# Reordering the transposes of the next block's input against the reciprocal spreads and value projections in the pipelined attention stage

A Trainium2 kernel in raw Bass, reviewed for correctness before it was run.

## The reference

~~~python
import numpy as np
import jax
import jax.numpy as jnp
def _softmax(x, axis=-1):
    return jax.nn.softmax(x, axis=axis)
def _gelu(x):
    return jax.nn.gelu(x, approximate=True)
def _silu(x):
    return jax.nn.silu(x)
def _sigmoid(x):
    return jax.nn.sigmoid(x)
def _layernorm(x, axis=-1, eps=1e-05):
    m = jnp.mean(x, axis=axis, keepdims=True)
    v = jnp.var(x, axis=axis, keepdims=True)
    return (x - m) / jnp.sqrt(v + eps)
def _scatter_add(tgt, idx, src, axis=0):
    return tgt.at[idx].add(src)
def _segment_sum(src, seg, n):
    return jax.ops.segment_sum(src, seg, n)
kernel_name = 'mk_seq_preln_d1_jaxref_r2_430cbf'
def setup_inputs(seed: int=0):
    np.random.seed(seed)
    _w = jnp.asarray
    def _L0_attn_setup():
        import jax, jax.numpy as jnp
        import numpy as np
        B, T, D, H = (4, 1024, 512, 16)
        HD = D // H
        EPS = 1e-06
        def _phi(x):
            return jax.nn.elu(x) + 1.0
        def _linear_attn(x, Wq, bq, Wk, bk, Wv, bv, Wo, bo):
            b, t, d = x.shape
            def proj(W, bias):
                y = x @ W.T + bias
                return y.reshape(b, t, H, HD).transpose(0, 2, 1, 3)
            qp = _phi(proj(Wq, bq))
            kp = _phi(proj(Wk, bk))
            v = proj(Wv, bv)
            q_tm = qp.transpose(2, 0, 1, 3)
            k_tm = kp.transpose(2, 0, 1, 3)
            v_tm = v.transpose(2, 0, 1, 3)
            kv0 = jnp.zeros((b, H, HD, HD), dtype=x.dtype)
            ks0 = jnp.zeros((b, H, HD), dtype=x.dtype)
            def step(carry, inp):
                kv, ksum = carry
                kt, vt, qt = inp
                kv = kv + jnp.einsum('bhd,bhe->bhde', kt, vt)
                ksum = ksum + kt
                num = jnp.einsum('bhd,bhde->bhe', qt, kv)
                den = jnp.einsum('bhd,bhd->bh', qt, ksum)[..., None] + EPS
                return ((kv, ksum), num / den)
            _, out_tm = jax.lax.scan(step, (kv0, ks0), (k_tm, v_tm, q_tm))
            out = out_tm.transpose(1, 0, 2, 3).reshape(b, t, d)
            return out @ Wo.T + bo
        key = jax.random.key(seed)
        ks = jax.random.split(key, 9)
        s = 1.0 / np.sqrt(D)
        return {'x': jax.random.normal(ks[0], (B, T, D), dtype=jnp.float32), 'Wq': jax.random.normal(ks[1], (D, D), dtype=jnp.float32) * s, 'bq': jnp.zeros((D,), dtype=jnp.float32), 'Wk': jax.random.normal(ks[2], (D, D), dtype=jnp.float32) * s, 'bk': jnp.zeros((D,), dtype=jnp.float32), 'Wv': jax.random.normal(ks[3], (D, D), dtype=jnp.float32) * s, 'bv': jnp.zeros((D,), dtype=jnp.float32), 'Wo': jax.random.normal(ks[4], (D, D), dtype=jnp.float32) * s, 'bo': jnp.zeros((D,), dtype=jnp.float32)}
    _L0_attn_in = _L0_attn_setup()
    def _L0_ffn_setup():
        import jax, jax.numpy as jnp
        import numpy as np
        CAPACITY_FACTOR = 1.25
        key = jax.random.key(seed)
        ks = jax.random.split(key, 6)
        B, S, H, E = (4, 2048, 512, 8)
        scale = 1.0 / np.sqrt(H)
        return {'tokens': jax.random.normal(ks[0], (B, S, H), dtype=jnp.float32), 'gate_w': jax.random.normal(ks[1], (E, H), dtype=jnp.float32) * scale, 'w1': jax.random.normal(ks[2], (E, H, H), dtype=jnp.float32) * scale, 'b1': jax.random.normal(ks[3], (E, H), dtype=jnp.float32) * 0.01, 'w2': jax.random.normal(ks[4], (E, H, H), dtype=jnp.float32) * scale, 'b2': jax.random.normal(ks[5], (E, H), dtype=jnp.float32) * 0.01}
    _L0_ffn_in = _L0_ffn_setup()
    _d = {'L0_attn_x': _L0_attn_in['x'], 'L0_attn_Wq': _L0_attn_in['Wq'], 'L0_attn_bq': _L0_attn_in['bq'], 'L0_attn_Wk': _L0_attn_in['Wk'], 'L0_attn_bk': _L0_attn_in['bk'], 'L0_attn_Wv': _L0_attn_in['Wv'], 'L0_attn_bv': _L0_attn_in['bv'], 'L0_attn_Wo': _L0_attn_in['Wo'], 'L0_attn_bo': _L0_attn_in['bo'], 'L0_ffn_gate_w': _L0_ffn_in['gate_w'], 'L0_ffn_w1': _L0_ffn_in['w1'], 'L0_ffn_b1': _L0_ffn_in['b1'], 'L0_ffn_w2': _L0_ffn_in['w2'], 'L0_ffn_b2': _L0_ffn_in['b2']}
    _x0 = _d['L0_attn_x']
    _d['L0_attn_x'] = jax.random.normal(jax.random.fold_in(jax.random.key(seed), 1), (16, 1024, 512), dtype=_x0.dtype)
    del _x0
    return _d
def reference(L0_attn_x, L0_attn_Wq, L0_attn_bq, L0_attn_Wk, L0_attn_bk, L0_attn_Wv, L0_attn_bv, L0_attn_Wo, L0_attn_bo, L0_ffn_gate_w, L0_ffn_w1, L0_ffn_b1, L0_ffn_w2, L0_ffn_b2):
    def _L0_attn_ref(x, Wq, bq, Wk, bk, Wv, bv, Wo, bo):
        import jax, jax.numpy as jnp
        import numpy as np
        B, T, D, H = (4, 1024, 512, 16)
        HD = D // H
        EPS = 1e-06
        def _phi(x):
            return jax.nn.elu(x) + 1.0
        def _linear_attn(x, Wq, bq, Wk, bk, Wv, bv, Wo, bo):
            b, t, d = x.shape
            def proj(W, bias):
                y = x @ W.T + bias
                return y.reshape(b, t, H, HD).transpose(0, 2, 1, 3)
            qp = _phi(proj(Wq, bq))
            kp = _phi(proj(Wk, bk))
            v = proj(Wv, bv)
            q_tm = qp.transpose(2, 0, 1, 3)
            k_tm = kp.transpose(2, 0, 1, 3)
            v_tm = v.transpose(2, 0, 1, 3)
            kv0 = jnp.zeros((b, H, HD, HD), dtype=x.dtype)
            ks0 = jnp.zeros((b, H, HD), dtype=x.dtype)
            def step(carry, inp):
                kv, ksum = carry
                kt, vt, qt = inp
                kv = kv + jnp.einsum('bhd,bhe->bhde', kt, vt)
                ksum = ksum + kt
                num = jnp.einsum('bhd,bhde->bhe', qt, kv)
                den = jnp.einsum('bhd,bhd->bh', qt, ksum)[..., None] + EPS
                return ((kv, ksum), num / den)
            _, out_tm = jax.lax.scan(step, (kv0, ks0), (k_tm, v_tm, q_tm))
            out = out_tm.transpose(1, 0, 2, 3).reshape(b, t, d)
            return out @ Wo.T + bo
        return _linear_attn(x, Wq, bq, Wk, bk, Wv, bv, Wo, bo)
    def _L0_ffn_ref(tokens, gate_w, w1, b1, w2, b2):
        import jax, jax.numpy as jnp
        import numpy as np
        CAPACITY_FACTOR = 1.25
        B, S, H = tokens.shape
        E = gate_w.shape[0]
        N = B * S
        cap = int(CAPACITY_FACTOR * N / E)
        x = tokens.reshape(N, H)
        probs = jax.nn.softmax(x @ gate_w.T, axis=-1)
        top2_w, top2_idx = jax.lax.top_k(probs, 2)
        a_e = top2_idx.reshape(-1)
        a_w = top2_w.reshape(-1)
        tok_id = jnp.arange(2 * N) // 2
        counts = jnp.bincount(a_e, length=E)
        keep = counts <= cap
        valid = keep[a_e]
        onehot = jax.nn.one_hot(a_e, E, dtype=jnp.int32)
        pos = jnp.take_along_axis(jnp.cumsum(onehot, axis=0) - 1, a_e[:, None], axis=1)[:, 0]
        p = jnp.where(valid, jnp.minimum(pos, cap - 1), cap)
        x_a = x[tok_id]
        buf = jnp.zeros((E, cap + 1, H), dtype=x.dtype).at[a_e, p].set(x_a)
        h = jax.nn.silu(jnp.einsum('ech,efh->ecf', buf, w1) + b1[:, None, :])
        y = jnp.einsum('ecf,egf->ecg', h, w2) + b2[:, None, :]
        contrib = y[a_e, p] * (a_w * valid.astype(x.dtype))[:, None]
        out = contrib.reshape(N, 2, H).sum(axis=1)
        return out.reshape(B, S, H)
    x = L0_attn_x
    x = x + _L0_attn_ref(_layernorm(x, axis=-1), L0_attn_Wq, L0_attn_bq, L0_attn_Wk, L0_attn_bk, L0_attn_Wv, L0_attn_bv, L0_attn_Wo, L0_attn_bo)
    x = x + _L0_ffn_ref(_layernorm(x, axis=-1), L0_ffn_gate_w, L0_ffn_w1, L0_ffn_b1, L0_ffn_w2, L0_ffn_b2)
    return x
_drawn_inputs = setup_inputs
def setup_inputs(seed=0):
    import zlib
    import numpy as np
    out = dict(_drawn_inputs(seed))
    spreads = {'L0_attn_bq': (0.0, 0.8),
     'L0_attn_bk': (0.0, 0.8),
     'L0_attn_bv': (0.0, 0.1),
     'L0_attn_bo': (0.0, 0.1)}
    factors = {'L0_attn_Wq': 8.0, 'L0_attn_Wk': 4.611}
    for name, (base, spread) in spreads.items():
        noise = np.random.default_rng([zlib.crc32(name.encode()), seed]).standard_normal(out[name].shape)
        drawn = base * np.exp(spread * noise) if base else spread * noise
        out[name] = jnp.asarray(drawn.astype(out[name].dtype))
    for name, factor in factors.items():
        out[name] = (out[name] * factor).astype(out[name].dtype)
    return out
~~~

## The kernel before

This version passed the check below.

Parts that the change does not touch are left out, as marked.

~~~python
from contextlib import ExitStack
import numpy as np
import concourse.bass as bass
import concourse.mybir as mybir
F32 = mybir.dt.float32
F32R = mybir.dt.float32r
I32 = mybir.dt.int32
ALU = mybir.AluOpType
ACT = mybir.ActivationFunctionType
AXX = mybir.AxisListType.X
P = 128
HEADS, HD = 16, 32
D = HEADS * HD
KD = D // P
HPG = P // HD
TPB = 4
BT = TPB * P
E = 8
EH = E // 2
DH = D // 2
HW = DH + EH
LN_EPS = 1e-5
DEN_EPS = 1e-6
CAPACITY_FACTOR = 1.25
CREDIT = 2
NBANK = 4
CHUNKS = {(0, 0): [("Q", 0)], (0, 1): [("K", 0)], (0, 2): [("Q", 1)],
          (1, 0): [("K", 1)], (1, 1): [("Q", 2)], (1, 2): [("K", 2)],
          (2, 0): [("Q", 3)], (2, 1): [("K", 3)], (2, 2): [("V", 0)],
          (3, 0): [("V", 1)], (3, 1): [("V", 2)], (3, 2): [("V", 3)]}
def ring_uses():
    uses = []
    for c in range(TPB):
        last = c == TPB - 1
        uses += [("DEN", 0)] * last + [("T", c)] + [("X", 0)] * last
        for n in range(3):
            if last and n == 1:
                uses += [("R", 0), ("R", 1)]
            for kind, j in CHUNKS[c, n]:
                uses += [(kind, j)] if kind != "V" else [("V", (j, 0)), ("V", (j, 1))]
            if last and n == 1:
                uses += [("X", 2), ("R", 2), ("R", 3)]
            elif last:
                uses += [("X", n + 1)]
        uses += [("O", (c, 0)), ("O", (c, 1))]
    return uses
USES = ring_uses()
BANK = {u: n % NBANK for n, u in enumerate(USES)}
def part_of(kind):
    return "attn" if kind in ("T", "O") else "turn" if kind == "X" else "proj"
def uses_of(parts):
    return [u for u in USES if part_of(u[0]) in parts]
def per_bank(parts):
    return [sum(BANK[u] == k for u in uses_of(parts)) for k in range(NBANK)]
ALL = ("attn", "proj", "turn")
class Step:
    def __init__(self, i, off, parts, base):
        self.i, self.off, self.parts, self.base = i, off, parts, base
    def has(self, part):
        return part in self.parts
    def lin(self, k, off, c=0):
        return self.i * (2 * k) + (k * off + c)
    def before(self, k):
        return self.base[k] if isinstance(self.i, int) else self.i * (2 * per_bank(ALL)[k]) + self.base[k]
    def use(self, u):
        k = BANK[u]
        rank = sum(BANK[v] == k for v in uses_of(self.parts)[:uses_of(self.parts).index(u)])
        n = self.base[k] + rank
        if isinstance(self.i, int):
            return k, n
        return k, self.i * (2 * per_bank(ALL)[k]) + n
class Sem:
    def __init__(self, handle, credit=0):
        self.handle, self.credit = handle, credit
def attention(nc, ctx, io, n_blocks, keepers):
    z_all, ident, ones = keepers["z_all"], keepers["ident"], keepers["ones"]
    x_t = io["x"].rearrange("(n p) d -> n p d", p=P)
    out_t = io["out"].rearrange("(n p) d -> n p d", p=P)
    def sb(name, shape, dt=F32):
        return ctx.enter_context(nc.sbuf_tensor(name, shape, dt))[:]
    def ps(name, shape):
        return ctx.enter_context(nc.psum_tensor(name, shape, F32))[:]
    def sem(name, credit=0):
        return Sem(ctx.enter_context(nc.semaphore(name)), credit)
    w_q = [sb(f"wq_{h}", [P, KD, D], F32R) for h in ("hi", "lo")]
    w_k = [sb(f"wk_{h}", [P, KD, D], F32R) for h in ("hi", "lo")]
    w_v = [sb(f"wv_{h}", [P, KD, 2, HW], F32R) for h in ("hi", "lo")]
    w_o = [sb(f"wo_{h}", [P, KD, 2, HW], F32R) for h in ("hi", "lo")]
    x_in = sb("x_in", [P, TPB, D])
    x_norm = sb("x_norm", [P, 2, D])
    xt = [sb(f"xt_{h}", [P, KD, BT], F32R) for h in ("hi", "lo")]
    q_raw = sb("q_raw", [P, KD, BT])
    q_div = sb("q_div", [P, KD, BT])
    q_diag = sb("q_diag", [P, 2, KD, HPG, P])
    k_t = sb("k_t", [P, 2, KD, BT])
    k_sum = sb("k_sum", [P, KD, BT])
    k_carry = sb("k_carry", [P, KD])
    e_tmp = sb("e_tmp", [P, 2, BT])
    v_tok = sb("v_tok", [P, TPB, D])
    k_tok = sb("k_tok", [P, D])
    s_mask = sb("s_mask", [P, 2, HPG, P])
    kv_diag = sb("kv_diag", [P, KD, P])
    o_t = [sb(f"o_{h}", [P, KD, P], F32R) for h in ("hi", "lo")]
    res = sb("res", [P, 2, D])
    den = sb("den", [P, BT])
    rden = [sb(f"rden_{h}", [P, BT], F32R) for h in ("hi", "lo")]
    causal = sb("causal", [P, P])
    diag_blocks = sb("diag_blocks", [P, P])
    head_cols = sb("head_cols", [P, HD])
    spread = sb("spread", [P, KD, P], F32R)
    bias = sb("bias", [P, 2, KD])
    bias_n = sb("bias_n", [P, 2, KD])
    bv_row = sb("bv_row", [P, D])
    bo_row = sb("bo_row", [P, D])
    bo_col = sb("bo_col", [P, KD])
    gw = sb("gw", [P, KD, E])
    gw_bo = sb("gw_bo", [P, KD, E])
    g_sum = sb("g_sum", [P, E])
    g_bo = sb("g_bo", [P, E])
    stats = sb("stats", [P, TPB, 6])
    mv0 = sb("mv0", [P, 2, TPB, 2])
    var0 = sb("var0", [P, 2, TPB])
    rstd0 = sb("rstd0", [P, 2, TPB])
    std0 = sb("std0", [P, TPB])
    stats1 = sb("stats1", [P, TPB, 6])
    mv1 = sb("mv1", [P, TPB, 2])
    var1 = sb("var1", [P, TPB])
    rstd1 = sb("rstd1", [P, TPB])
    gate_x = sb("gate_x", [P, 2, TPB, E])
    gate_o = sb("gate_o", [P, TPB, E])
    z_a = sb("z_a", [P, TPB, E])
    z_b = sb("z_b", [P, TPB, E])
    neg_half = sb("neg_half", [P, TPB])
    ring = ps("ring", [P, NBANK, 512])
    s_ps = ps("s_ps", [P, 2, HPG, P])
    num_ps = ps("num_ps", [P, KD, P])
    kv_ps = ps("kv_ps", [P, KD, P])
    def over(ap, n):
        ap = ap if len(ap.shape) == 3 else ap.unsqueeze(2)
        return ap.to_broadcast([ap.shape[0], ap.shape[1], n])
    def repeat(ap, n):
        return ap.unsqueeze(1).to_broadcast([ap.shape[0], n, ap.shape[1]])
    spread_f = e_tmp[:, 0].rearrange("p (g m) -> p g m", g=KD)
    stages = {"wq_t": q_raw, "wk_t": q_div, "wv_t": k_t[:, 0], "wo_t": k_t[:, 1],
              "wo": k_sum}
    w_load = {name: sem(f"load_{name}") for name in stages}
    small_load, pool_set, dve_set = sem("small_load"), sem("pool_set"), sem("dve_set")
    act_hi, pe_gate, dve_gate = sem("act_hi"), sem("pe_gate"), sem("dve_gate")
    splits = [("wq_t", w_q), ("wk_t", w_k), ("wv_t", w_v), ("wo_t", w_o)]
    N_SMALL = 7
    def halves(ap):
        return ap.rearrange("p k h w -> p (k h) w")[:, :, 0:DH]
    def gates_of(ap):
        return ap.rearrange("p k h w -> p (k h) w")[:, :, DH:HW]
    with nc.Block() as block:
        @block.sync
        def _(sp):
# ... lines 158 to 301 left out
    loops = (n_blocks - 2) // 2
    base_m1 = per_bank(("turn",))
    base_0 = [a + b for a, b in zip(base_m1, per_bank(("proj", "turn")))]
    def base_at(t):
        return [a + b * t for a, b in zip(base_0, per_bank(ALL))]
    def run(eng, body):
        body(Step(0, -2, ("turn",), [0] * NBANK))
        body(Step(0, -1, ("proj", "turn"), base_m1))
        with eng.Fori(0, loops) as i:
            body(Step(i, 0, ALL, base_at(0)))
# ... lines 312 to 327 left out
    def _(sp):
# ... lines 329 to 350 left out
        def body(st):
# ... lines 352 to 358 left out
            for c in range(TPB):
                last = c == TPB - 1
                nxt = (t + 1, 0) if last else (t, c + 1)
                if not last or st.has("proj"):
                    load_diag(st, *nxt)
                if c == 0 and st.has("turn"):
                    load_x(st)
                if not last or st.has("proj"):
# ... lines 367 to 376 left out
    def _(pe):
        def turn(st, c):
            u = ("X", c)
            bank = claim(pe, st, u)
# ... lines 381 to 383 left out
            filled(u, mm)
        def project(st, kind, g):
            u = (kind, g)
            w = w_q if kind == "Q" else w_k
            bank = claim(pe, st, u)
            n = 0
            for k in range(KD):
                for a, b in ((0, 0), (0, 1), (1, 0)):
                    mm = pe.matmul(bank, w[a][:, k, g * P:(g + 1) * P], xt[b][:, k, :],
                                   start=n == 0, stop=n == 3 * KD - 1)
                    n += 1
            filled(u, mm)
        def two_halves(st, kind, c, rows, w):
            banks = [claim(pe, st, (kind, (c, h))) for h in range(2)]
            n = 0
            for k in range(KD):
                for a, b in ((0, 0), (0, 1), (1, 0)):
                    for h in range(2):
                        mm = pe.matmul(banks[h][:, 0:HW], rows[a](k), w[b][:, k, h, :],
                                       start=n == 0, stop=n == 3 * KD - 1)
                        if n == 3 * KD - 1:
                            filled((kind, (c, h)), mm)
                    n += 1
        def chunk(st, c, m):
            for kind, j in CHUNKS[c, m]:
                if kind != "V":
                    project(st, kind, j)
                else:
                    two_halves(st, "V", j, [lambda k, h=h: xt[h][:, k, j * P:(j + 1) * P] for h in range(2)], w_v)
        def denominators(st):
            u = ("DEN", 0)
            bank = claim(pe, st, u)
            wait(pe, prod, st.lin(KD, st.off + 1, KD))
            for g in range(KD):
                mm = pe.matmul(bank[g * HD:(g + 1) * HD, :], head_cols, k_sum[:, g, :], start=True, stop=True,
                               tile_position=(0, g * HD))
            filled(u, mm)
        def spread_reciprocals(st, groups):
            if groups[0] == 0:
                wait(pe, rden_lo, st.lin(1, st.off + 1, 1))
            for g in groups:
                u = ("R", g)
                bank = claim(pe, st, u)
                for h in range(2):
                    mm = pe.matmul(bank, spread[:, g, :], rden[h], start=h == 0, stop=h == 1)
                filled(u, mm)
        def scores(st, c, g):
            idx = st.lin(TPB * KD, st.off, c * KD + g)
            wait(pe, masked, idx - 1)
            if g == 0:
                wait(pe, diag_load[c % 2], st.lin(TPB // 2 * 16 * HPG, st.off, (c // 2 + 1) * 16 * HPG))
            done(scored, pe.matmul(s_ps[:, g % 2], k_t[:, st.off % 2, g, c * P:(c + 1) * P],
                                   q_diag[:, c % 2, g], start=True, stop=True))
        def turn_keys(st, c):
            u = ("T", c)
            bank = claim(pe, st, u)
            for g in range(KD):
                mm = pe.transpose(bank[:, g * P:(g + 1) * P], k_t[:, st.off % 2, g, c * P:(c + 1) * P], ident)
            filled(u, mm)
        def from_state(st, c):
            wait(pe, o_lo, st.lin(TPB, st.off, c))
            if first_tile(st, c):
                return
            wait(pe, kv_masked, kv_before(st, c))
            for g in range(KD):
                pe.matmul(num_ps[:, g], kv_diag[:, g], q_div[:, g, c * P:(c + 1) * P],
                          start=g == 0, stop=False, skip_group_check=True)
        def from_tile(st, c, g):
            wait(pe, masked, st.lin(TPB * KD, st.off, c * KD + g + 1))
            for j in range(HPG):
                col = (g * HPG + j) * HD
                mm = pe.matmul(num_ps[j * HD:(j + 1) * HD, g], v_tok[:, c, col:col + HD],
                               s_mask[:, g % 2, j], start=first_tile(st, c) and g == 0,
                               stop=g == KD - 1, skip_group_check=True, tile_position=(0, j * HD))
            if g == KD - 1:
                done(summed, mm)
        def add_state(st, c):
            if last_tile(st, c):
                return
            wait_free(pe, st, ("T", c))
            for g in range(KD):
                mm = pe.matmul(kv_ps[:, g], k_tok[:, g * P:(g + 1) * P], v_tok[:, c, g * P:(g + 1) * P],
                               start=first_tile(st, c) and g == 0, stop=g == KD - 1, skip_group_check=True)
            done(kv_done, mm)
        def body(st):
            attn, proj, turns = (st.has(p) for p in ALL)
            if not attn and not proj:
                for c in range(TPB):
                    turn(st, c)
                return
            for c in range(TPB):
                last = c == TPB - 1
                if last and proj:
                    denominators(st)
                if attn:
                    scores(st, c, 0)
                    scores(st, c, 1)
                    turn_keys(st, c)
                if last and turns:
                    turn(st, 0)
                if proj:
                    if c == 0:
                        wait_step_before(pe, st, "X")
                    chunk(st, c, 0)
                if last and turns:
                    turn(st, 1)
                if attn:
                    if c == 0:
                        wait_step_before(pe, st, "V")
                    from_state(st, c)
                    from_tile(st, c, 0)
                    scores(st, c, 2)
                    from_tile(st, c, 1)
                    scores(st, c, 3)
                    add_state(st, c)
                if proj:
                    if last:
                        spread_reciprocals(st, (0, 1))
                    chunk(st, c, 1)
                if attn:
                    from_tile(st, c, 2)
                    from_tile(st, c, 3)
                if last and turns:
                    turn(st, 2)
                if proj:
                    if last:
                        spread_reciprocals(st, (2, 3))
                    chunk(st, c, 2)
                if last and turns:
                    turn(st, 3)
                if attn:
                    wait(pe, o_lo, st.lin(TPB, st.off, c + 1))
                    two_halves(st, "O", c, [lambda k, h=h: o_t[h][:, k, :] for h in range(2)], w_o)
        give(pe, scored)
        run(pe, body)
    @block.scalar
    def _(act):
        def relu_exp(st, kind, g):
            u, m = (kind, g), kind == "K"
            bank = wait_full(act, st, u)
            if g:
                wait_free(act, st, (kind, g - 1))
            else:
                wait_step_before(act, st, kind)
            n = st.lin(2 * KD, st.off + 1, phi_index(kind, g) + 1)
            done(phi_relu, act.activation(e_tmp[:, m], bank, ACT.Relu, bias=bias_n[:, m, g:g + 1], scale=-1.0))
            wait(act, phi_relu, n)
            done(phi_exp, act.activation(e_tmp[:, m], e_tmp[:, m], ACT.Exp, scale=-1.0))
        def turn_hi(st, c):
            bank = wait_full(act, st, ("X", c))
            done(xt_hi, act.activation(xt[0][:, :, c * P:(c + 1) * P], bank.rearrange("p (k t) -> p k t", k=KD),
                                       ACT.Copy))
        def chunk(st, c, m):
            for kind, j in CHUNKS[c, m]:
                if kind != "V":
                    relu_exp(st, kind, j)
        def body(st):
            attn, proj, turns = (st.has(p) for p in ALL)
            if not attn and not proj:
                for c in range(TPB):
                    turn_hi(st, c)
                return
            for c in range(TPB):
                last = c == TPB - 1
                if last and proj:
                    u = ("DEN", 0)
                    release(u, act.activation(den, wait_full(act, st, u), ACT.Copy, bias=DEN_EPS))
                if attn:
                    u = ("T", c)
                    release(u, act.activation(k_tok, wait_full(act, st, u), ACT.Copy))
                if last and turns:
                    turn_hi(st, 0)
                if proj:
                    chunk(st, c, 0)
                if last and turns:
                    turn_hi(st, 1)
                if last and proj:
                    wait(act, den_rec, st.lin(1, st.off + 1, 1))
                    done(rden_hi, act.activation(rden[0], den, ACT.Copy))
                if proj:
                    chunk(st, c, 1)
                if last and turns:
                    turn_hi(st, 2)
                if attn:
                    wait(act, summed, st.lin(TPB, st.off, c + 1))
                    done(o_hi, act.activation(o_t[0], num_ps, ACT.Copy))
                if proj:
                    chunk(st, c, 2)
                if last and turns:
                    turn_hi(st, 3)
        run(act, body)
    @block.vector
    def _(dve):
        def mask_scores(st, c, g):
            idx = st.lin(TPB * KD, st.off, c * KD + g)
            wait(dve, scored, idx + 1)
            done(masked, dve.tensor_tensor(s_mask[:, g % 2], s_ps[:, g % 2], repeat(causal, HPG), ALU.mult))
        def mask_state(st, c):
            if not last_tile(st, c):
                wait(dve, kv_done, kv_before(st, c) + 1)
                done(kv_masked, dve.tensor_tensor(kv_diag, kv_ps, repeat(diag_blocks, KD), ALU.mult))
        def phi(st, kind, g):
            u, m = (kind, g), kind == "K"
            bank = wait_full(dve, st, u)
            wait(dve, phi_exp, st.lin(2 * KD, st.off + 1, phi_index(kind, g) + 1))
            par = (st.off + 1) % 2
            out = k_t[:, par, g] if m else q_raw[:, g]
            release(u, dve.scalar_tensor_tensor(out, bank, bias[:, m, g:g + 1], e_tmp[:, m], ALU.add, ALU.max))
        def key_sums(st, g):
            par = (st.off + 1) % 2
            out = k_t[:, par, g]
            n = st.lin(KD, st.off + 1, g + 1)
            wait_free(dve, st, ("K", g))
            start = 0.0 if par == 0 else k_carry[:, g:g + 1]
            done(k_scan, dve.tensor_tensor_scan(k_sum[:, g], out, out, start, ALU.add, ALU.max))
            wait(dve, k_scan, n)
            done(k_carried, dve.tensor_copy(k_carry[:, g:g + 1], k_sum[:, g, BT - 1:BT]))
        def values(st, c):
            for h in range(2):
                u = ("V", (c, h))
                bank = wait_full(dve, st, u)
                dve.tensor_tensor(v_tok[:, c, h * DH:(h + 1) * DH], bank[:, 0:DH],
                                  bv_row[:, h * DH:(h + 1) * DH], ALU.add)
                release(u, dve.tensor_copy(gate_x[:, (st.off + 1) % 2, c, h * EH:(h + 1) * EH], bank[:, DH:HW]))
        def chunk(st, c, m):
            for kind, j in CHUNKS[c, m]:
                values(st, j) if kind == "V" else phi(st, kind, j)
        def chunk_sums(st, c, m):
            for kind, j in CHUNKS[c, m]:
                if kind == "K":
                    key_sums(st, j)
        def divide(st, groups):
            for g in groups:
                u = ("R", g)
                bank = wait_full(dve, st, u)
                release(u, dve.tensor_tensor(q_div[:, g], bank, q_raw[:, g], ALU.mult))
        def turn_lo(st, c):
            u = ("X", c)
            bank = wait_full(dve, st, u).rearrange("p (k t) -> p k t", k=KD)
            wait(dve, xt_hi, st.lin(TPB, st.off + 2, c + 1))
            t = slice(c * P, (c + 1) * P)
            release(u, dve.tensor_tensor(xt[1][:, :, t], bank, xt[0].bitcast(F32)[:, :, t], ALU.subtract))
        def moments(st, tiles):
            a = st.off + 2
            for c in tiles:
                wait(dve, x_load[c], st.lin(16, a, 16))
                done(x_stat, dve.bn_stats(stats[:, c], x_in[:, c]))
            if tiles[0] == 0:
                wait(dve, gx_done, st.lin(1, a - 1))
            for c in tiles:
                wait_alone(dve, x_stat, st.lin(TPB, a, c + 1))
                done(x_aggr, dve.bn_aggr(mv0[:, a % 2, c], stats[:, c]))
        def normalise(st, c):
            a = st.off + 2
            if c == 0:
                wait(dve, x_rstd, st.lin(1, a, 1))
            done(x_normed, dve.tensor_scalar(x_norm[:, c % 2], x_in[:, c], mv0[:, a % 2, c, 0:1],
                                             rstd0[:, a % 2, c:c + 1], ALU.subtract, ALU.mult))
        def residual(st, c):
            if c == 0:
                wait(dve, z_done, st.lin(1, st.off))
            wait(dve, res_bias, st.lin(TPB, st.off, c + 1))
            for h in range(2):
                u = ("O", (c, h))
                bank = wait_full(dve, st, u)
                cols = slice(h * DH, (h + 1) * DH)
                dve.tensor_tensor(res[:, c % 2, cols], bank[:, 0:DH], res[:, c % 2, cols], ALU.add)
                release(u, dve.tensor_tensor(gate_o[:, c, h * EH:(h + 1) * EH], bank[:, DH:HW],
                                             g_bo[:, h * EH:(h + 1) * EH], ALU.add))
            wait_free(dve, st, ("O", (c, 1)))
            done(x1_stat, dve.bn_stats(stats1[:, c], res[:, c % 2]))
            wait_alone(dve, x1_stat, st.lin(TPB, st.off, c + 1))
            done(x1_aggr, dve.bn_aggr(mv1[:, c], stats1[:, c]))
        def body(st):
            attn, proj, turns = (st.has(p) for p in ALL)
            if not attn:
                moments(st, range(TPB))
            if not attn and not proj:
                for c in range(2):
                    normalise(st, c)
                for c in range(TPB):
                    turn_lo(st, c)
                    if c < 2:
                        normalise(st, c + 2)
                return
            for c in range(TPB):
                last = c == TPB - 1
                if attn:
                    mask_scores(st, c, 0)
                    mask_scores(st, c, 1)
                if last and proj:
                    wait_free(dve, st, ("DEN", 0))
                    done(den_rec, dve.reciprocal(den, den))
                if last and turns:
                    turn_lo(st, 0)
                    normalise(st, 2)
                if proj:
                    chunk(st, c, 0)
                    chunk_sums(st, c, 0)
                if last and turns:
                    turn_lo(st, 1)
                    normalise(st, 3)
                if attn:
                    mask_scores(st, c, 2)
                    mask_scores(st, c, 3)
                    mask_state(st, c)
                    if c == 1 and turns:
                        moments(st, (0, 1))
                if last and proj:
                    divide(st, (0, 1))
                if proj:
                    chunk(st, c, 1)
                if last and turns:
                    turn_lo(st, 2)
                if attn:
                    wait(dve, o_hi, st.lin(TPB, st.off, c + 1))
                    done(o_lo, dve.tensor_tensor(o_t[1], num_ps, o_t[0].bitcast(F32), ALU.subtract))
                if proj:
                    chunk_sums(st, c, 1)
                    if last:
                        divide(st, (2, 3))
                if attn:
                    if c == 1 and turns:
                        moments(st, (2, 3))
                if proj:
                    chunk(st, c, 2)
                    chunk_sums(st, c, 2)
                if c == 2 and turns:
                    normalise(st, 0)
                    normalise(st, 1)
                if last and turns:
                    turn_lo(st, 3)
                if attn:
                    residual(st, c)
        give(dve, *free, masked, o_lo, x1_stat)
        run(dve, body)
    @block.gpsimd
    def _(pool):
        def rstds(st):
            a = st.off + 2
            wait_alone(pool, x_aggr, st.lin(TPB, a, TPB))
            done(x_var, pool.tensor_scalar(var0[:, a % 2], mv0[:, a % 2, :, 1], LN_EPS, None, ALU.add))
            wait(pool, x_var, st.lin(1, a, 1))
            done(x_rstd, pool.tensor_tensor(rstd0[:, a % 2], var0[:, a % 2], neg_half, ALU.pow))
        def products(st, g):
            wait(pool, k_carried, st.lin(KD, st.off + 1, g + 1))
            done(prod, pool.tensor_tensor(k_sum[:, g], k_sum[:, g], q_raw[:, g], ALU.mult))
        def linked(s, st, off, per):
            n = [0]
            def link(ins):
                n[0] += 1
                done(s, ins)
                wait(pool, s, st.lin(per, off, n[0]))
            return link
        def gate_in(st):
            b = (st.off + 1) % 2
            link = linked(gx_link, st, st.off + 1, 3)
            wait_free(pool, st, ("V", (TPB - 1, 1)))
            wait_free(pool, st, ("V", (TPB - 1, 0)))
            link(pool.tensor_tensor(std0, var0[:, b], rstd0[:, b], ALU.mult))
            link(pool.tensor_tensor(gate_x[:, b], gate_x[:, b], over(std0, E), ALU.mult))
            link(pool.tensor_tensor(z_a, repeat(g_sum, TPB), over(mv0[:, b, :, 0:1], E), ALU.mult))
            done(gx_done, pool.tensor_tensor(gate_x[:, b], gate_x[:, b], z_a, ALU.add))
        def logits(st):
            b = st.off % 2
            link = linked(z_link, st, st.off, 6)
            wait_free(pool, st, ("O", (TPB - 1, 1)))
            wait(pool, x1_aggr, st.lin(TPB, st.off, TPB))
            wait_alone(pool, gx_done, st.lin(1, st.off, 1))
            link(pool.tensor_scalar(var1, mv1[:, :, 1], LN_EPS, None, ALU.add))
            link(pool.tensor_tensor(rstd1, var1, neg_half, ALU.pow))
            link(pool.tensor_tensor(z_b, repeat(g_sum, TPB), over(mv1[:, :, 0:1], E), ALU.mult))
            link(pool.tensor_tensor(z_b, gate_x[:, b], z_b, ALU.subtract))
            link(pool.tensor_tensor(z_b, z_b, gate_o, ALU.add))
            tiles = st.lin(TPB, st.off)
            link(pool.tensor_tensor(z_all[:, bass.ds(tiles, TPB), :], z_b, over(rstd1, E), ALU.mult))
            done(z_done, pool.tensor_copy(keepers["moments"][:, bass.ds(tiles, TPB), 0:1], mv1[:, :, 0:1]))
            pool.tensor_copy(keepers["moments"][:, bass.ds(tiles, TPB), 1:2], rstd1.unsqueeze(2))
        def chunk(st, c, m):
            for kind, j in CHUNKS[c, m]:
                if kind == "K":
                    products(st, j)
        def body(st):
            attn, proj, turns = (st.has(p) for p in ALL)
            if not attn and not proj:
                rstds(st)
                return
            for c in range(TPB):
                last = c == TPB - 1
                if attn:
                    wait(pool, res_load[c % 2], st.lin(TPB // 2 * 16, st.off, (c // 2 + 1) * 16))
                    done(res_bias, pool.tensor_tensor(res[:, c % 2], res[:, c % 2], bo_row, ALU.add))
                if proj:
                    for m in range(3):
                        chunk(st, c, m)
                if c == 1 and turns:
                    rstds(st)
                if last and proj:
                    wait(pool, rden_hi, st.lin(1, st.off + 1, 1))
                    done(rden_lo, pool.tensor_tensor(rden[1], den, rden[0].bitcast(F32), ALU.subtract))
                    gate_in(st)
                if last and attn:
                    logits(st)
        give(pool, z_done)
        run(pool, body)
def choose(nc, io, keepers, capacity):
    z, keep, any_kept, ones = (keepers[n] for n in ("z_all", "keep", "any_kept", "ones"))
    T = z.shape[1]
    with ExitStack() as ctx:
        def sb(name, shape, dt=F32):
            return ctx.enter_context(nc.sbuf_tensor(name, shape, dt))[:]
        eq, key, left, picked = (sb(n, [P, T, E]) for n in ("eq", "key", "left", "picked"))
        top = sb("top", [P, T])
        order = sb("order", [P, E])
        count = sb("count", [P, E])
        total = ctx.enter_context(nc.psum_tensor("total", [P, 512], F32))[:]
        dve_done, act_done, pe_done = (ctx.enter_context(nc.semaphore(n))
                                       for n in ("choose_dve", "choose_act", "choose_pe"))
        EXP_READY = E + 2
        wide = lambda ap: ap.unsqueeze(2).to_broadcast([P, T, E])
        block = ctx.enter_context(nc.Block())
        counted = []
        @block.vector
        def _(dve):
            n = [0]
            def link(ins):
                n[0] += 1
                ins.then_inc(dve_done, 1)
                dve.wait_ge(dve_done, n[0])
# ... lines 813 to 847 left out
def experts(nc, io, n_blocks, keepers):
    wts, keep, any_kept, moments, ident = (keepers[n] for n in ("z_all", "keep", "any_kept", "moments", "ident"))
    out_b = io["out"].rearrange("(n c p) d -> n p c d", c=TPB, p=P)
    with ExitStack() as ctx:
        def sb(name, shape, dt=F32):
            return ctx.enter_context(nc.sbuf_tensor(name, shape, dt))[:]
        def sem(name, credit=0):
            return Sem(ctx.enter_context(nc.semaphore(name)), credit)
# ... lines 856 to 866 left out
        pt = ctx.enter_context(nc.psum_tensor("e_pt", [P, TPB, 512], F32))[:]
        ph = ctx.enter_context(nc.psum_tensor("e_ph", [P, 2, 512], F32))[:]
        py = ctx.enter_context(nc.psum_tensor("e_py", [P, 2, 512], F32))[:]
# ... lines 870 to 895 left out
        def _(sp):
            def body(i):
                wait(sp, out_store, i * 16)
                sp.dma_start(acc, out_b[i, :, :, :]).then_inc(x1_load.handle, 16)
                def load(n, uses, e, idx):
                    wait(sp, y_added, (idx - 1) * TPB)
                    for dst, src in ((w1[:, n], io["w1_t"]), (w2[:, n], io["w2_t"])):
# ... lines 903 to 918 left out
        def _(dve):
            def body(i):
# ... lines 921 to 926 left out
                for c in range(TPB):
                    done(normed, dve.tensor_scalar(norm[:, c], acc[:, c], mom[:, c, 0:1], mom[:, c, 1:2],
                                                   ALU.subtract, ALU.mult))
                def add(n, uses, e, idx):
                    for c in range(TPB):
                        m = idx * TPB + c
# ... lines 933 to 942 left out
        def _(pe):
            def body(i):
                for c in range(TPB):
# ... lines 946 to 950 left out
                    done(turned, mm)
                def expert(n, uses, e, idx):
                    for g in range(KD):
                        wait(pe, h_out, idx * KD + g - 1)
                        if g == 0:
                            wait(pe, w_load[n], uses * 64)
                            wait(pe, turned_out, (i + 1) * TPB)
                        for k in range(KD):
# ... lines 959 to 971 left out
        def _(act):
            def body(i):
                for c in range(TPB):
                    wait(act, turned, i * TPB + c + 1)
                    done(turned_out, act.activation(xt[:, :, c * P:(c + 1) * P],
                                                    pt[:, c].rearrange("p (k t) -> p k t", k=KD), ACT.Copy))
                def hidden(n, uses, e, idx):
                    for g in range(KD):
                        wait(act, h_full, idx * KD + g + 1)
# ... lines 981 to 984 left out
def program(nc, io, n_tok):
    n_tiles = n_tok // P
    with ExitStack() as keep:
        def sb(name, shape, dt=F32):
            return keep.enter_context(nc.sbuf_tensor(name, shape, dt))[:]
# ... lines 990 to 997 left out
def kernel(L0_attn_x, L0_attn_Wq, L0_attn_bq, L0_attn_Wk, L0_attn_bk, L0_attn_Wv, L0_attn_bv, L0_attn_Wo,
# ... lines 999 to 1011 left out
    io = {name[3:]: nc.dram_tensor(name, a.shape, mybir.dt.from_np(a.dtype), kind="ExternalInput").ap()
          for name, a in arrays.items()}
    io["out"] = nc.dram_tensor("out", (n_tok, D), F32, kind="ExternalOutput").ap()
# ... lines 1015 to 1018 left out
~~~

## The change

The attention stage runs three blocks in flight: attention on block t, projections for t+1, and transposes of the normalised input for t+2, all sharing a ring of four PSUM banks. The change brings the third transpose of the last tile forward, directly before the first pair of reciprocal spreads. The aim is to give PE work while the reciprocal of the denominators is not ready yet. The ring's use list and the order of work on PE, ACT and DVE are all moved together, so bank numbers and semaphore counts follow from `ring_uses()`.

~~~diff
--- before.py
+++ after.py
@@ -34,13 +34,13 @@
         last = c == TPB - 1
         uses += [("DEN", 0)] * last + [("T", c)] + [("X", 0)] * last
         for n in range(3):
             if last and n == 1:
-                uses += [("R", 0), ("R", 1)]
+                uses += [("X", 2), ("R", 0), ("R", 1)]
             for kind, j in CHUNKS[c, n]:
                 uses += [(kind, j)] if kind != "V" else [("V", (j, 0)), ("V", (j, 1))]
             if last and n == 1:
-                uses += [("X", 2), ("R", 2), ("R", 3)]
+                uses += [("R", 2), ("R", 3)]
             elif last:
                 uses += [("X", n + 1)]
         uses += [("O", (c, 0)), ("O", (c, 1))]
     return uses
@@ -495,17 +495,17 @@
                     scores(st, c, 2)
                     from_tile(st, c, 1)
                     scores(st, c, 3)
                     add_state(st, c)
+                if last and turns:
+                    turn(st, 2)
                 if proj:
                     if last:
                         spread_reciprocals(st, (0, 1))
                     chunk(st, c, 1)
                 if attn:
                     from_tile(st, c, 2)
                     from_tile(st, c, 3)
-                if last and turns:
-                    turn(st, 2)
                 if proj:
                     if last:
                         spread_reciprocals(st, (2, 3))
                     chunk(st, c, 2)
@@ -556,15 +556,15 @@
                 if proj:
                     chunk(st, c, 0)
                 if last and turns:
                     turn_hi(st, 1)
+                if last and turns:
+                    turn_hi(st, 2)
                 if last and proj:
                     wait(act, den_rec, st.lin(1, st.off + 1, 1))
                     done(rden_hi, act.activation(rden[0], den, ACT.Copy))
                 if proj:
                     chunk(st, c, 1)
-                if last and turns:
-                    turn_hi(st, 2)
                 if attn:
                     wait(act, summed, st.lin(TPB, st.off, c + 1))
                     done(o_hi, act.activation(o_t[0], num_ps, ACT.Copy))
                 if proj:
@@ -688,14 +688,14 @@
                     mask_scores(st, c, 3)
                     mask_state(st, c)
                     if c == 1 and turns:
                         moments(st, (0, 1))
+                if last and turns:
+                    turn_lo(st, 2)
                 if last and proj:
                     divide(st, (0, 1))
                 if proj:
                     chunk(st, c, 1)
-                if last and turns:
-                    turn_lo(st, 2)
                 if attn:
                     wait(dve, o_hi, st.lin(TPB, st.off, c + 1))
                     done(o_lo, dve.tensor_tensor(o_t[1], num_ps, o_t[0].bitcast(F32), ALU.subtract))
                 if proj:
~~~

## The check

The check is the build for the chip, then a run in the instruction-level simulator with its race detector on. The run must end, and the outputs must be finite and agree with the reference within bounds. The ways it can end:

A. it passes
B. a data race: two accesses to the same memory (SBUF, PSUM or DRAM) that nothing orders, a PSUM bank conflict among them
C. a semaphore race: a wait that different increments can meet, or an increment or clear that is not ordered with a wait and can change what the wait sees
D. deadlock or hang: instructions wait on each other for ever, whether the build finds the cycle, the simulator stops, or the run times out
E. NaN or inf turns up in an output or on the way
F. wrong values: finite, but they differ from the reference by more than the check allows
G. a read of memory that was never written or still holds another tile's data, or an access out of bounds
H. the build refuses the kernel: no space, an operand or instruction that the hardware rules do not allow, or a check of the builder such as low-precision accumulation
I. the chip stops the program with an error

## The review, before the run

The helpers `claim`, `filled`, `release` and `wait_full` are not shown. They are read here as per-bank counters driven by `Step.use`.

**Ring order.** From index 19 the new list reads DEN, T3, X0, V10, V11, X1, X2(25), R0(26), R1(27), V20(28), V21(29), R2(30), R3(31), V30, V31, X3, O30, O31. PE claims in exactly that order: `turn(st, 2)` follows `add_state`, then come `spread_reciprocals(st, (0, 1))` and `chunk(st, c, 1)`. DVE drains X2, R0, R1, V2, R2, R3 in the same order. There are still 37 uses, and the X banks stay 1, 0, 1, 2. Counts are derived from the list, so fills and releases agree in prologue, loop and epilogue.

**Deadlock.** ACT now waits for X2 before `rden_hi`. PE's path to X2 needs the T3 copy, `masked`, `kv_masked` and the earlier `o_lo`, none of which needs `rden_hi`. DVE runs `turn_lo(st, 2)` after `mask_state`, whose `kv_done` PE gives before X2. No cycle appears.

**x_norm.** `normalise(st, 2)` follows `turn_lo(st, 0)`, which waited for the X0 transposes. It overwrites slot 0 safely and early enough for the moved transpose.

**Bank clashes and semaphores.** R0 (bank 2) follows V10 and R1 (bank 3) follows V11. V20 (bank 0) follows X1 and V21 (bank 1) follows X2. Each refill waits for the previous release, so releases by ACT and DVE on one bank stay serial.

**xt, the place that deserves the least trust.** `xt` has a hi and a lo array, but only one buffer of `[P, KD, BT]`, with no block parity. In step t it holds block t+1 for the projections. It is overwritten 128 columns at a time by `turn_hi` and `turn_lo` with block t+2.

All Q and K projections finish by c = 2. V(j) still reads `xt[h][:, k, j * P:(j + 1) * P]`, and V1, V2 and V3 are the chunks of c = 3. Column group j may therefore be replaced only after V(j) has been multiplied.

Nothing names this rule. It held because PE issued `turn(st, j)` after V(j), so a full X(j) implied that V(j) had been read. X0 follows V0, X1 follows V1, X3 follows V3, and the old X2 followed V2.

Now X2 is filled before `chunk(st, 3, 1)`, which is V2. ACT waits only for X2 to be full and then writes `xt[0][:, :, 256:384]`. DVE then writes `xt[1]` for the same columns. Both carry block t+2.

**Race or wrong value.** `two_halves` claims both banks before its first matmul: `banks = [claim(pe, st, (kind, (c, h))) for h in range(2)]`. V21 sits in bank 1, whose previous use is X2. V2 therefore waits for `turn_lo(st, 2)` to release that bank, and `turn_lo` itself waited for `xt_hi`. The overwrite is ordered before every V2 read, so the race detector should see ordered accesses. V2 then uses the wrong block's tokens every time.

**Extent.** Sixteen batches of 1024 tokens make 32 blocks. Every step with both proj and turn is affected, so blocks 0 to 30 get tile 2 of blocks 1 to 31. Only the last block, projected in a step without turns, is right.

That is 31 × 128 = 3968 of 16384 value rows. The same matmul carries the gate columns, so `gate_x` of those tokens is wrong too.

The false rows enter the running state and reach later tokens of the batch. If weights are roughly even, about 128 independent wrong rows near token 384 shift the head output by roughly sqrt(256)/384 ≈ 0.04 rms, with larger peaks. The three-product hi/lo arithmetic aims far below that. All values remain finite, and the denominators use only Q and K, so they stay correct.

**Build and memory.** Shapes, allocations and instruction kinds are unchanged, and every buffer read has been written.

Chances: A 3%, B 9%, C 1%, D 3%, E 1%, F 81%, G 1%, H 1%, I 0%.

Forecast: F

## The result

The version gave wrong values.

~~~text
output 0 (16, 1024, 512): relative error 2.509e-02 (under 2e-2 is asked for); farthest at (2, 383, 452): -0.673730194568634 for -0.469687819480896
~~~

## The repair

A later version passed the same check. Against the failing version:

~~~diff
--- before.py
+++ after.py
@@ -29,23 +29,23 @@
           (2, 0): [("Q", 3)], (2, 1): [("K", 3)], (2, 2): [("V", 0)],
           (3, 0): [("V", 1)], (3, 1): [("V", 2)], (3, 2): [("V", 3)]}
 def ring_uses():
     uses = []
     for c in range(TPB):
         last = c == TPB - 1
         uses += [("DEN", 0)] * last + [("T", c)] + [("X", 0)] * last
         for n in range(3):
             if last and n == 1:
-                uses += [("X", 2), ("R", 0), ("R", 1)]
+                uses += [("R", 0), ("R", 1)]
             for kind, j in CHUNKS[c, n]:
                 uses += [(kind, j)] if kind != "V" else [("V", (j, 0)), ("V", (j, 1))]
             if last and n == 1:
-                uses += [("R", 2), ("R", 3)]
+                uses += [("R", 2), ("R", 3), ("X", 2)]
             elif last:
                 uses += [("X", n + 1)]
         uses += [("O", (c, 0)), ("O", (c, 1))]
     return uses
 USES = ring_uses()
 BANK = {u: n % NBANK for n, u in enumerate(USES)}
 def part_of(kind):
     return "attn" if kind in ("T", "O") else "turn" if kind == "X" else "proj"
 def uses_of(parts):
@@ -490,30 +490,30 @@
                 if attn:
                     if c == 0:
                         wait_step_before(pe, st, "V")
                     from_state(st, c)
                     from_tile(st, c, 0)
                     scores(st, c, 2)
                     from_tile(st, c, 1)
                     scores(st, c, 3)
                     add_state(st, c)
-                if last and turns:
-                    turn(st, 2)
                 if proj:
                     if last:
                         spread_reciprocals(st, (0, 1))
                     chunk(st, c, 1)
                 if attn:
                     from_tile(st, c, 2)
                     from_tile(st, c, 3)
+                if last and proj:
+                    spread_reciprocals(st, (2, 3))
+                if last and turns:
+                    turn(st, 2)
                 if proj:
-                    if last:
-                        spread_reciprocals(st, (2, 3))
                     chunk(st, c, 2)
                 if last and turns:
                     turn(st, 3)
                 if attn:
                     wait(pe, o_lo, st.lin(TPB, st.off, c + 1))
                     two_halves(st, "O", c, [lambda k, h=h: o_t[h][:, k, :] for h in range(2)], w_o)
         give(pe, scored)
         run(pe, body)
     @block.scalar
@@ -551,28 +551,28 @@
                 if attn:
                     u = ("T", c)
                     release(u, act.activation(k_tok, wait_full(act, st, u), ACT.Copy))
                 if last and turns:
                     turn_hi(st, 0)
                 if proj:
                     chunk(st, c, 0)
                 if last and turns:
                     turn_hi(st, 1)
-                if last and turns:
-                    turn_hi(st, 2)
                 if last and proj:
                     wait(act, den_rec, st.lin(1, st.off + 1, 1))
                     done(rden_hi, act.activation(rden[0], den, ACT.Copy))
                 if proj:
                     chunk(st, c, 1)
                 if attn:
                     wait(act, summed, st.lin(TPB, st.off, c + 1))
                     done(o_hi, act.activation(o_t[0], num_ps, ACT.Copy))
+                if last and turns:
+                    turn_hi(st, 2)
                 if proj:
                     chunk(st, c, 2)
                 if last and turns:
                     turn_hi(st, 3)
         run(act, body)
     @block.vector
     def _(dve):
         def mask_scores(st, c, g):
             idx = st.lin(TPB * KD, st.off, c * KD + g)
@@ -683,31 +683,31 @@
                 if last and turns:
                     turn_lo(st, 1)
                     normalise(st, 3)
                 if attn:
                     mask_scores(st, c, 2)
                     mask_scores(st, c, 3)
                     mask_state(st, c)
                     if c == 1 and turns:
                         moments(st, (0, 1))
-                if last and turns:
-                    turn_lo(st, 2)
                 if last and proj:
                     divide(st, (0, 1))
                 if proj:
                     chunk(st, c, 1)
+                if last and proj:
+                    divide(st, (2, 3))
                 if attn:
                     wait(dve, o_hi, st.lin(TPB, st.off, c + 1))
                     done(o_lo, dve.tensor_tensor(o_t[1], num_ps, o_t[0].bitcast(F32), ALU.subtract))
+                if last and turns:
+                    turn_lo(st, 2)
                 if proj:
                     chunk_sums(st, c, 1)
-                    if last:
-                        divide(st, (2, 3))
                 if attn:
                     if c == 1 and turns:
                         moments(st, (2, 3))
                 if proj:
                     chunk(st, c, 2)
                     chunk_sums(st, c, 2)
                 if c == 2 and turns:
                     normalise(st, 0)
                     normalise(st, 1)
~~~

## Which parts matter

Each of these was run through the same check:

- only the part of the repair at lines 42 to 500 (from `uses += [("R", 2), ("R", 3)]`) of the failing version: deadlocked ("DeadlockException: Deadlock detected! / simulate(): machine quiescent with 8 timeline(s) still parked — deadlock: /   core 0 I-219: parked on SemWait { wait: SyncWait { sync_type: semaphore, id: 118, ant_name: Some("ring_free3"), wait_mode: sem_ge_imm, wait_value: Some(10), wait_reg: None }, receive_overhead_ns: 0 }")
- only the part of the repair at lines 508 to 510 (from `if proj:`) of the failing version: failed with a data race ("PsumBankConflict: PSUM bank conflict (core 0): DVE READ(ring) and the earlier PE WRITE(ring) both use PSUM bank 1, partitions 0-31, and nothing orders them: the earlier instruction is PE instruction #236 and engine DVE is only synchronized with PE instructions through #228. Two engines may not access one 2048-byte PSUM bank within the same 32-partition quadrant at the same time, reads included and whether or not their bytes overlap (here partitions 0-127 on PE and 0-127 on DVE): the bank is one single-ported RAM per partition and the hardware does not ar")
- only the part of the repair at lines 560 to 570 (from `if last and turns:`) of the failing version: deadlocked ("DeadlockException: Deadlock detected! / simulate(): machine quiescent with 44 timeline(s) still parked — deadlock: /   core 0 I-1434: parked on DeviceAcquire { device: Engine { engine: PE, component: WAIT_STAGE }, role: OTHER, parts: DeviceParts { mask: 65535, mode: 0 } }")
- only the part of the repair at lines 692 to 693 (from `if last and turns:`) of the failing version: deadlocked ("DeadlockException: Deadlock detected! / simulate(): machine quiescent with 51 timeline(s) still parked — deadlock: /   core 0 I-219: parked on SemWait { wait: SyncWait { sync_type: semaphore, id: 118, ant_name: Some("ring_free3"), wait_mode: sem_ge_imm, wait_value: Some(9), wait_reg: None }, receive_overhead_ns: 0 }")
- only the part of the repair at lines 698 to 704 (from `if attn:`) of the failing version: failed with a data race ("PsumBankConflict: PSUM bank conflict (core 0): DVE READ(ring) and the earlier PE WRITE(ring) both use PSUM bank 1, partitions 0-31, and nothing orders them: the earlier instruction is PE instruction #244 and engine DVE is only synchronized with PE instructions through #232. Two engines may not access one 2048-byte PSUM bank within the same 32-partition quadrant at the same time, reads included and whether or not their bytes overlap (here partitions 0-127 on PE and 0-127 on DVE): the bank is one single-ported RAM per partition and the hardware does not ar")
- the repair without its part at lines 38 to 38 (from `uses += [("X", 2), ("R", 0), ("R", 1)]`) of the failing version: deadlocked ("DeadlockException: Deadlock detected! / simulate(): machine quiescent with 8 timeline(s) still parked — deadlock: /   core 0 I-219: parked on SemWait { wait: SyncWait { sync_type: semaphore, id: 118, ant_name: Some("ring_free3"), wait_mode: sem_ge_imm, wait_value: Some(10), wait_reg: None }, receive_overhead_ns: 0 }")

## Why

**Fault.** `xt` is a single pair of `[P, KD, BT]` arrays (hi and lo) with no block parity. In step t it holds block t+1 for the projections, while X(c) replaces column group c with block t+2. V(j) reads `xt[h][:, k, j * P:(j + 1) * P]`, so X(j) may only come after V(j). The change put `turn(st, 2)` before `chunk(st, c, 1)`, which at c = 3 is V2.

**Order of events.** In the failing list X2 is use 25 (bank 1), V20 is use 28 (bank 0) and V21 is use 29 (bank 1).

1. PE fills X2.
2. ACT's `turn_hi(st, 2)` writes `xt[0]` columns 256 to 383. DVE's `turn_lo(st, 2)` waits for `xt_hi`, writes `xt[1]` and releases bank 1.
3. `two_halves` claims both banks before its first matmul, so V21's claim of bank 1 holds all of V2 behind that release.

In each step that both projects and turns, every V2 matmul therefore reads the next block, in a fixed order. That fits a wrong value with no race reported. The body of `claim` is not shown.

**The message.** With 512-token blocks, (2, 383) is the last row of tile 2 of a batch's first block. All 128 false value rows are in its sum, 128 of 384 rows. That share is largest there, since at row 895 it is 256 of 896. The farthest error fits this.

Blocks 0 to 30 are affected, 3968 of 16384 value rows. The same matmul makes `gate_x`, so those gate values are false too. How much that adds is not settled: 32768 choices over 8 experts average 4096 against a cap of 2560, and an expert over its cap contributes nothing. How the relative error is formed is not shown.

**The cure.** The repair moves PE's `turn(st, 2)` behind `chunk(st, c, 1)`. X2 full then means that V2 has been multiplied, because matmuls complete in program order (the Trainium skill, "TensorE: Matmul & The Clock Gate"). ACT and DVE write only after `wait_full` on X2. This removes the early overwrite and does not merely hide it.

**The rest of the repair.** Putting X2 behind R2 and R3, and `divide(st, (2, 3))` before `o_lo`, is a schedule choice. The version before the change passed with X2 directly after V2 and ahead of R2 and R3. Going back to that order is also a repair, and it has run. Once a new ring order is chosen, the list and all three engines must follow it. The part runs show this:

- Lines 42 to 500 alone, and the repair without line 38, each leave X2 twice in `USES`. Both deadlock on the same wait (`ring_free3`, value 10).
- Lines 508 to 510 alone make PE turn X2 twice, and lines 698 to 704 alone make DVE drain it twice. Both end in a bank 1 conflict.
- Lines 692 to 693 alone remove the only drain of X2 in the tile loop, so it is never released there.
- Lines 560 to 570 alone: on PE, `chunk(st, c, 1)` stands before `from_tile(st, c, 3)`. On ACT, `wait(act, summed, ...)` stands before `turn_hi(st, 2)`. PE at V21 waits for DVE's release of X2, DVE waits for ACT's `xt_hi`, and ACT waits for the `summed` that PE gives later. By the code this closes in steps with attention. It also supports V21 waiting on X2.

None of the five parts that were run alone cured the kernel; line 38 alone was not run. The repair without its ACT part was not run. By the code it would deadlock: ACT would wait for X2 before `rden_hi`, while PE would need `rden_lo` before X2.

**Not settled.** Each deadlock message prints one of several parked timelines. `ring_free3` is not named for X2's bank in the failing list, so the printed waiter may lie downstream.

## On a chip

Yes, by the code: the same semaphore order holds on a chip, so V2 would multiply the next block's tokens in every step that also turns, and return finite wrong numbers without an error. This rests on the code alone; no chip run is shown.

## The review in hindsight

The review was right. The deciding step was to state the unnamed rule of the single `xt` buffer, "Column group j may therefore be replaced only after V(j) has been multiplied", and to test each X against its V in PE's new order.

The second step that mattered was separating F from B. It noticed that V21 shares bank 1 with X2 and that `two_halves` claims both banks first. The overwrite is therefore ordered before every V2 read, and a race detector has nothing to report. The run of lines 560 to 570 alone, which deadlocked, fits that chain.

One small gap: it says `gate_x` is wrong for the affected tokens without weighing what follows. The reference drops every expert whose count passes the cap, and the average count of 4096 is above 2560, so false gates may move the output little. The review did estimate the shift of the head output; the measured error exceeded the bound, which the review was not given, by about a quarter.

## What to carry to other kernels

When work is moved earlier in a software pipeline, list every single-buffered tensor that the moved work leads other engines to overwrite, and find its last reader in the new order. Consistent semaphore counts and bank numbers say nothing about which generation of data a reader gets: an overwrite fully ordered before the read gives wrong values and no race report. When a shared ring order changes, move the use list and every engine's claim and drain together; the partial edits here ended in deadlocks or bank conflicts.
